# A change to a kernel

A Trainium2 kernel in Tile for eight cores. Each change is traced through the code before it is run; then its result is given, and at the end why.

## The inputs

From the reference program:

~~~python
kernel_name = 'mk_sandwich_d1_jaxref_r4_d1c13b'
_drawn_inputs = setup_float32
def setup_float32(seed: int=0):
    np.random.seed(seed)
    _w = jnp.asarray
    def _L0_attn_setup():
        import jax, jax.numpy as jnp
        import numpy as np
        EMBED_DIM = 512
        NUM_HEADS = 16
        HEAD_DIM = EMBED_DIM // NUM_HEADS
        WINDOW = 128
        THETA = 10000.0
        def _rope_cos_sin(seq_len, dim, dtype):
            inv_freq = 1.0 / THETA ** (jnp.arange(0, dim, 2, dtype=jnp.float32) / dim)
            t = jnp.arange(seq_len, dtype=jnp.float32)
            angles = t[:, None] * inv_freq[None, :]
            angles = jnp.repeat(angles, 2, axis=-1)
            return (jnp.cos(angles).astype(dtype), jnp.sin(angles).astype(dtype))
        def _rotate_half(x):
            x2 = x.reshape(*x.shape[:-1], x.shape[-1] // 2, 2)
            rot = jnp.stack([-x2[..., 1], x2[..., 0]], axis=-1)
            return rot.reshape(x.shape)
        key = jax.random.key(0)
        k1, k2, k3, k4 = jax.random.split(key, 4)
        x = jax.random.normal(k1, (2, 512, EMBED_DIM), dtype=jnp.float32)
        scale = 1.0 / np.sqrt(EMBED_DIM)
        W_qkv = jax.random.normal(k2, (EMBED_DIM, 3 * EMBED_DIM), dtype=jnp.float32) * scale
        W_out = jax.random.normal(k3, (EMBED_DIM, EMBED_DIM), dtype=jnp.float32) * scale
        b_out = jax.random.normal(k4, (EMBED_DIM,), dtype=jnp.float32) * 0.01
        return {'x': x, 'W_qkv': W_qkv, 'W_out': W_out, 'b_out': b_out}
    _L0_attn_in = _L0_attn_setup()
    def _L0_ffn_setup():
        import jax, jax.numpy as jnp
        import numpy as np
        D_MODEL = 512
        D_EXPERT = 2048
        EPS = 1e-08
        def ternary_quant(w):
            scale = jnp.mean(jnp.abs(w)) + EPS
            q = jnp.clip(jnp.round(w / scale), -1.0, 1.0) * scale
            return w + jax.lax.stop_gradient(q - w)
        key = jax.random.key(0)
        k_x, k_up, k_gate, k_down = jax.random.split(key, 4)
        std_in = 1.0 / np.sqrt(D_MODEL)
        std_exp = 1.0 / np.sqrt(D_EXPERT)
        return {'x': jax.random.normal(k_x, (4, 512, D_MODEL), dtype=jnp.float32), 'W_up': jax.random.normal(k_up, (D_EXPERT, D_MODEL), dtype=jnp.float32) * std_in, 'W_gate': jax.random.normal(k_gate, (D_EXPERT, D_MODEL), dtype=jnp.float32) * std_in, 'W_down': jax.random.normal(k_down, (D_MODEL, D_EXPERT), dtype=jnp.float32) * std_exp}
    _L0_ffn_in = _L0_ffn_setup()
    _d = {'L0_attn_x': _L0_attn_in['x'], 'L0_attn_W_qkv': _L0_attn_in['W_qkv'], 'L0_attn_W_out': _L0_attn_in['W_out'], 'L0_attn_b_out': _L0_attn_in['b_out'], 'L0_ffn_W_up': _L0_ffn_in['W_up'], 'L0_ffn_W_gate': _L0_ffn_in['W_gate'], 'L0_ffn_W_down': _L0_ffn_in['W_down']}
    _x0 = _d['L0_attn_x']
    _d['L0_attn_x'] = jax.random.normal(jax.random.fold_in(jax.random.key(0), 1), (2, 2048, 512), dtype=_x0.dtype)
    del _x0
    return _d
def setup_float32(seed=0):
    import zlib
    import numpy as np
    out = dict(_drawn_inputs(seed))
    spreads = {}
    factors = {}
    for name, (base, spread) in spreads.items():
        noise = np.random.default_rng([zlib.crc32(name.encode()), seed]).standard_normal(out[name].shape)
        drawn = base * np.exp(spread * noise) if base else spread * noise
        out[name] = jnp.asarray(drawn.astype(out[name].dtype))
    for name, factor in factors.items():
        out[name] = (out[name] * factor).astype(out[name].dtype)
    return out
def setup_inputs():
    return {k: jnp.asarray(v).astype(jnp.bfloat16) for k, v in setup_float32(0).items()}
~~~

## The kernel

This version passes the check below. Lines that stand in the diff are not repeated here, as marked.

~~~python
import numpy as np
# ... lines 2 to 14 stand in the diff
        "L0_ffn_W_up": (c, None),
        "L0_ffn_W_gate": (c, None),
        "L0_ffn_W_down": (None, c),
    }
def _tables():
    bf = ml_dtypes.bfloat16
    inv = 1.0 / 10000.0 ** (np.arange(0, 32, 2, dtype=np.float32) / 32)
    rc = np.zeros((8, 128, 1280), np.float32)
    dim = np.arange(128) % 32
    for p in range(8):
        pos = (p % 4) * 512 - 128 + np.arange(640)
        pos = np.maximum(pos, 0).astype(np.float32)
        ang = pos[None, :] * inv[dim // 2][:, None]
        rc[p, :, :640] = np.cos(ang)
        rc[p, :, 640:] = np.sin(ang)
    qi = np.arange(128)[:, None]
    kj = np.arange(128)[None, :]
    m = np.zeros((128, 256), np.float32)
    m[:, :128] = np.where(kj >= qi, 0, -1e30)
    m[:, 128:] = np.where(kj <= qi, 0, -1e30)
    mk = np.zeros((8, 128, 384), np.float32)
    for p in range(8):
        mk[p, :, :256] = m
        if p % 4 == 0:
            mk[p, :, :128] = -1e30
            mk[p, :, 256:] = -1e30
    ident = np.eye(128, dtype=np.float32)
    rot = np.zeros((128, 128), np.float32)
# ... lines 43 to 117 stand in the diff
        sall = P.tile([1, 8, 3], F32, name="sall")
        nc.vector.tensor_copy(out=smine[:], in_=pb[0:1, 0:3])
        with tc.collective(replica_groups=G8, shared_outs=[sall[:]], sems=1) as cc:
            (recv,) = cc.sems
# ... lines 122 to 128 stand in the diff
        rs1 = P.tile([128, 5], F32, name="rs1")
# ... lines 130 to 146 stand in the diff
        nc.vector.tensor_reduce(out=tot[:], in_=pb[:, 0:24].rearrange("p (r c) -> p c r", r=8), axis=AX, op=ALU.add)
        scl = P.tile([128, 3], F32, name="scl")
        nc.vector.tensor_scalar(out=scl[:], in0=tot[:], scalar1=1.0 / (2048 * 512), scalar2=1e-8, op0=ALU.mult, op1=ALU.add)
        hp = P.tile([128, 3], F32, name="hp")
# ... lines 151 to 217 stand in the diff
                                        (WUG[1][:].rearrange("p r a b c -> p r (a b c)"), stg_ug[:, 1].rearrange("p a b c -> p (a b c)")),
                                        (WD[:].rearrange("p r a b -> p r (a b)"), stg_d[:].rearrange("p a b -> p (a b)")))):
                cc.remote_dma_broadcast_einops(d, s, remote_sem=ss[i], repeat="R p f -> S p R f")
# ... lines 221 to 371 stand in the diff
~~~

## The check

Each version is built for the chip and then run in the instruction-level simulator with its race detector on. The run must end, and the outputs must be finite and agree with the reference within bounds. A version can fail by a data race, a semaphore race, a deadlock, NaN or inf, wrong values, a read of memory that it has not written, or a refusal by the build. The simulator fills memory that was never written with NaN and refuses most reads of bytes that still belong to an earlier tile. Tile gives a tile its slot at its first write; tiles of one tag take their slots in the order in which the code first writes them, while other ready work may be reordered; a deadlock over slots is found when the kernel is built.

## Change 1, to the kernel above

~~~diff
--- before.py
+++ after.py
@@ -2,13 +2,22 @@
 import ml_dtypes
 from contextlib import ExitStack
 from concourse import bass, mybir
+from concourse.libnrt import (
+    TRN2_NUM_CORES_PER_NODE,
+    PhysicalAddress,
+    get_dma_mask_from_physical,
+    logical_to_physical_core_id,
+)
+from concourse.kernels.custom_comms.operand import DstId, remote_transfer
 BF = mybir.dt.bfloat16
 F32 = mybir.dt.float32
+I32 = mybir.dt.int32
 ALU = mybir.AluOpType
 AF = mybir.ActivationFunctionType
 AX = mybir.AxisListType.X
 EPS = 1e-5
 SC = 1.0 / float(np.sqrt(32.0))
+SAFE = 60.0
 def input_shard_spec():
     c = ("core_a", "core_b", "hbm")
     return {
@@ -43,75 +52,87 @@
     for i in range(0, 128, 2):
         rot[i + 1, i] = -1.0
         rot[i, i + 1] = 1.0
-    cst = np.concatenate([ident, rot, m], axis=1)
+    hb = np.zeros((128, 32), np.float32)
+    for i in range(128):
+        hb[i, i // 32] = 1.0
+    cst = np.concatenate([ident, rot, m, hb], axis=1)
     return rc.astype(bf), mk.astype(bf), cst.astype(bf)
 def kernel(tc, ins, outs):
     nc = tc.nc
     x = ins["L0_attn_x"][:, :, :].rearrange("b s d -> (b s) d")
     out = outs[0][:, :, :].rearrange("b s d -> (b s) d")
     rc_np, mk_np, cst_np = _tables()
-    rc_d = nc.inline_tensor(rc_np, name="rope_tab_v1")
-    mk_d = nc.inline_tensor(mk_np, name="mask_tab_v1")
-    cst_d = nc.inline_tensor(cst_np, name="cst_tab_v1")
+    rc_d = nc.inline_tensor(rc_np, name="rope_tab")
+    mk_d = nc.inline_tensor(mk_np, name="mask_tab")
+    cst_d = nc.inline_tensor(cst_np, name="cst_tab")
     pid = nc.sync.partition_id()
     pida = nc.scalar.partition_id()
+    is0 = pid == 0
     G8 = [list(range(8))]
+    NODE = TRN2_NUM_CORES_PER_NODE
+    phys_of = [[logical_to_physical_core_id(lg, n, trn_type="TRN2") for lg in range(NODE)] for n in range(2)]
     with ExitStack() as st:
         P = st.enter_context(tc.sbuf_pool(name="per", bufs=1))
         W2 = st.enter_context(tc.sbuf_pool(name="w2", bufs=2))
-        W1 = st.enter_context(tc.sbuf_pool(name="w1", bufs=1))
-        W4 = st.enter_context(tc.sbuf_pool(name="w4", bufs=4))
-        PS = st.enter_context(tc.psum_pool(name="ps", bufs=4))
-        PSS = st.enter_context(tc.psum_pool(name="pss", bufs=1))
-        def bank(dt=F32, shape=(128, 512)):
-            return PS.tile(list(shape), dt, tag="b", name="b")
-        xt = P.tile([128, 5, 512], BF, name="xt")
-        halo = (pid * 512 + 3968) % 4096
-        nc.sync.dma_start(out=xt[:, 0, :], in_=x[bass.ds(halo, 128), :])
-        nc.sync.dma_start(
-            out=xt[:, 1:5, :],
-            in_=x[bass.ds(pid * 512, 512), :].rearrange("(n p) d -> p n d", p=128),
-        )
+        W3 = st.enter_context(tc.sbuf_pool(name="w3", bufs=3))
+        PM = st.enter_context(tc.psum_pool(name="pm", bufs=1))
         wu = P.tile([128, 2, 512], BF, name="wu")
         wg = P.tile([128, 2, 512], BF, name="wg")
         wd = P.tile([128, 4, 256], BF, name="wd")
         nc.scalar.dma_start(out=wu[:], in_=ins["L0_ffn_W_up"][:, :].rearrange("(n p) d -> p n d", p=128))
         nc.scalar.dma_start(out=wg[:], in_=ins["L0_ffn_W_gate"][:, :].rearrange("(n p) d -> p n d", p=128))
         nc.scalar.dma_start(out=wd[:], in_=ins["L0_ffn_W_down"][:, :].rearrange("(n p) d -> p n d", p=128))
-        cst = P.tile([128, 512], BF, name="cst")
+        xt = P.tile([128, 5, 512], BF, name="xt")
+        halo = (pid * 512 + 3968) % 4096
+        nc.sync.dma_start(
+            out=xt[:, 1:5, :],
+            in_=x[bass.ds(pid * 512, 512), :].rearrange("(n p) d -> p n d", p=128),
+        )
+        nc.sync.dma_start(out=xt[:, 0, :], in_=x[bass.ds(halo, 128), :])
+        cst = P.tile([128, 544], BF, name="cst")
         nc.sync.dma_start(out=cst[:], in_=cst_d[:, :])
-        ident, rotm, maskg = cst[:, 0:128], cst[:, 128:256], cst[:, 256:512]
-        wqkv = P.tile([128, 4, 1536], BF, name="wqkv")
-        nc.sync.dma_start(out=wqkv[:], in_=ins["L0_attn_W_qkv"][:, :].rearrange("(k p) f -> p k f", p=128))
+        ident, rotm, maskg, hbm = cst[:, 0:128], cst[:, 128:256], cst[:, 256:512], cst[:, 512:544]
+        wq_src = ins["L0_attn_W_qkv"][:, :].rearrange("(k p) f -> p k f", p=128)
+        wqkv = [P.tile([128, 4, 384], BF, name=f"wqkv{a}") for a in range(4)]
         rc = P.tile([128, 1280], BF, name="rc")
+        mk = P.tile([128, 384], BF, name="mk")
+        nc.sync.dma_start(out=wqkv[0][:], in_=wq_src[:, :, 0:384])
         nc.scalar.dma_start(out=rc[:], in_=rc_d[bass.ds(pida, 1), :, :].rearrange("o p f -> (o p) f"))
-        mk = P.tile([128, 384], BF, name="mk")
-        nc.scalar.dma_start(out=mk[:], in_=mk_d[bass.ds(pida, 1), :, :].rearrange("o p f -> (o p) f"))
+        for a in range(1, 4):
+            nc.sync.dma_start(out=wqkv[a][:], in_=wq_src[:, :, a * 384:(a + 1) * 384])
+        nc.sync.dma_start(out=mk[:], in_=mk_d[bass.ds(pid, 1), :, :].rearrange("o p f -> (o p) f"))
         wout = P.tile([128, 4, 512], BF, name="wout")
         nc.sync.dma_start(out=wout[:], in_=ins["L0_attn_W_out"][:, :].rearrange("(k p) f -> p k f", p=128))
         bout = P.tile([128, 512], BF, name="bout")
-        nc.gpsimd.memset(bout[:], 0.0)
-        nc.scalar.dma_start(out=bout[0:1, :], in_=ins["L0_attn_b_out"][:].rearrange("(o f) -> o f", o=1))
         ones = P.tile([128, 128], BF, name="ones")
-        nc.vector.memset(ones[:], 1.0)
         onesf = P.tile([128, 128], F32, name="onesf")
         nc.vector.memset(onesf[:], 1.0)
+        nc.vector.memset(ones[:], 1.0)
         negh = P.tile([128, 8], F32, name="negh")
         nc.vector.memset(negh[:], -0.5)
         zb = P.tile([128, 1], F32, name="zb")
         nc.vector.memset(zb[:], 0.0)
-        mpad = P.tile([128, 2, 4, 128], BF, name="mpad")
-        nc.gpsimd.memset(mpad[:], 0.0)
+        nc.gpsimd.memset(bout[:], 0.0)
+        nc.sync.dma_start(out=bout[0:1, :], in_=ins["L0_attn_b_out"][:].rearrange("(o f) -> o f", o=1))
+        mpad = P.tile([128, 4, 128], BF, name="mpad")
+        negmT = P.tile([128, 4, 4, 128], BF, name="negmT")
         va = P.tile([128, 5, 16, 33], BF, name="va")
-        nc.gpsimd.memset(va[:], 1.0)
+        nc.vector.memset(va[:, :, :, 32:33], 1.0)
+        nc.vector.memset(negmT[:], 0.0)
         sums = P.tile([128, 3], F32, name="sums")
-        junk = P.tile([128, 1024], BF, name="junk")
+        junk = W2.tile([128, 1024], BF, tag="ta", name="junk")
         nc.vector.tensor_reduce(out=sums[:, 0:1], in_=wu[:].rearrange("p a b -> p (a b)"), axis=AX, op=ALU.add,
                                 apply_absolute_value=True)
         nc.scalar.activation(out=junk[:], in_=wg[:].rearrange("p a b -> p (a b)"), func=AF.Abs, bias=zb[:],
                              accum_out=sums[:, 1:2])
-        nc.vector.tensor_reduce(out=sums[:, 2:3], in_=wd[:].rearrange("p a b -> p (a b)"), axis=AX, op=ALU.add,
-                                apply_absolute_value=True)
+        nc.scalar.activation(out=junk[:], in_=wd[:].rearrange("p a b -> p (a b)"), func=AF.Abs, bias=zb[:],
+                             accum_out=sums[:, 2:3])
+        pst = ExitStack()
+        PS = pst.enter_context(tc.psum_pool(name="ps", bufs=7))
+        def bank(dt=F32, shape=(128, 512)):
+            return PS.tile(list(shape), dt, tag="b", name="b")
+        def mbank(dt=F32, shape=(128, 512)):
+            return PM.tile(list(shape), dt, tag="m", name="m")
         pb = bank()
         nc.tensor.matmul(pb[0:1, 0:3], lhsT=onesf[:, 0:1], rhs=sums[:], start=True, stop=True)
         smine = P.tile([1, 3], F32, name="smine")
@@ -122,7 +143,7 @@
             n = cc.remote_dma_broadcast_einops(sall[:], smine[:], remote_sem=recv, repeat="R p f -> S p R f")
             cc.wait_inc(recv, n or 16, acquire=[sall[:]])
         def stats(src, mv):
-            bs = W4.tile([128, 6], F32, tag="bs", name="bs")
+            bs = W3.tile([128, 6], F32, tag="bs", name="bs")
             nc.vector.bn_stats(out=bs[:], in_=src)
             nc.vector.bn_aggr(out=mv, in_=bs[:])
         mv1 = P.tile([128, 5, 2], F32, name="mv1")
@@ -130,17 +151,18 @@
         xn = P.tile([128, 5, 512], BF, name="xn")
         xnT = P.tile([128, 4, 640], BF, name="xnT")
         ve = P.tile([128, 5], F32, name="ve")
-        for t in range(5):
+        for t in (1, 2, 3, 4, 0):
             stats(xt[:, t, :], mv1[:, t, :])
         nc.vector.tensor_scalar(out=ve[:], in0=mv1[:, :, 1], scalar1=EPS, scalar2=None, op0=ALU.add)
         nc.gpsimd.tensor_tensor(out=rs1[:], in0=ve[:], in1=negh[:, 0:5], op=ALU.pow)
-        for t in range(5):
+        for t in (1, 2, 3, 4, 0):
             nc.vector.tensor_scalar(out=xn[:, t, :], in0=xt[:, t, :], scalar1=mv1[:, t, 0:1], scalar2=rs1[:, t:t + 1],
                                     op0=ALU.subtract, op1=ALU.mult)
             pt = bank(BF)
             for k in range(4):
                 nc.tensor.transpose(pt[:, k * 128:(k + 1) * 128], xn[:, t, k * 128:(k + 1) * 128], ident)
-            nc.vector.tensor_copy(out=xnT[:, :, t * 128:(t + 1) * 128], in_=pt[:].rearrange("p (k c) -> p k c", k=4))
+            nc.scalar.activation(out=xnT[:, :, t * 128:(t + 1) * 128], in_=pt[:].rearrange("p (k c) -> p k c", k=4),
+                                 func=AF.Copy)
         pb = bank()
         nc.tensor.matmul(pb[:, 0:24], lhsT=onesf[0:1, :], rhs=sall[:].rearrange("o r c -> o (r c)"), start=True, stop=True)
         tot = P.tile([128, 3], F32, name="tot")
@@ -151,67 +173,31 @@
         nc.vector.tensor_scalar(out=hp[:], in0=scl[:], scalar1=0.5, scalar2=None, op0=ALU.mult)
         hn = P.tile([128, 3], F32, name="hn")
         nc.vector.tensor_scalar(out=hn[:], in0=scl[:], scalar1=-0.5, scalar2=None, op0=ALU.mult)
+        stg_ug = P.tile([128, 2, 2, 4, 128], BF, name="stg_ug")
+        stg_d = P.tile([128, 2, 512], BF, name="stg_d")
+        for i, wt in enumerate((wu, wg, wd)):
+            A = W2.tile([128, 1024], BF, tag="ta", name="ta")
+            B = W2.tile([128, 1024], BF, tag="tb", name="tb")
+            src = wt[:].rearrange("p a b -> p (a b)")
+            nc.vector.tensor_scalar(out=A[:], in0=src, scalar1=hp[:, i:i + 1], scalar2=None, op0=ALU.is_gt)
+            nc.vector.tensor_scalar(out=B[:], in0=src, scalar1=hn[:, i:i + 1], scalar2=-1.0, op0=ALU.is_ge, op1=ALU.add)
+            for eh in range(2):
+                pb = bank()
+                for k in range(4):
+                    c0 = (eh * 512 + k * 128) if i < 2 else (k * 256 + eh * 128)
+                    for j, M in enumerate((A, B)):
+                        nc.tensor.matmul(pb[:, k * 128:(k + 1) * 128], lhsT=M[:, c0:c0 + 128], rhs=ident,
+                                         start=(j == 0), stop=(j == 1))
+                dst = stg_ug[:, eh, i, :, :].rearrange("p k c -> p (k c)") if i < 2 else stg_d[:, eh, :]
+                nc.scalar.activation(out=dst, in_=pb[:], func=AF.Copy)
         e2 = P.tile([128, 1], F32, name="e2")
         nc.vector.tensor_scalar(out=e2[:], in0=scl[:, 1:2], scalar1=scl[:, 2:3], scalar2=2.0, op0=ALU.mult, op1=ALU.mult)
         nc.vector.reciprocal(out=e2[:], in_=e2[:])
         nc.vector.tensor_scalar(out=e2[:], in0=e2[:], scalar1=scl[:, 0:1], scalar2=None, op0=ALU.mult)
         eps2 = P.tile([128, 1], F32, name="eps2")
         nc.vector.tensor_scalar(out=eps2[:], in0=e2[:], scalar1=e2[:], scalar2=EPS, op0=ALU.mult, op1=ALU.mult)
-        stg_ug = P.tile([128, 2, 2, 4, 128], BF, name="stg_ug")
-        stg_d = P.tile([128, 2, 512], BF, name="stg_d")
-        AB = []
-        for i, wt in enumerate((wu, wg, wd)):
-            A = P.tile([128, 1024], BF, name=f"ta{i}")
-            B = P.tile([128, 1024], BF, name=f"tb{i}")
-            src = wt[:].rearrange("p a b -> p (a b)")
-            nc.vector.tensor_scalar(out=A[:], in0=src, scalar1=hp[:, i:i + 1], scalar2=None, op0=ALU.is_gt)
-            nc.vector.tensor_scalar(out=B[:], in0=src, scalar1=hn[:, i:i + 1], scalar2=-1.0, op0=ALU.is_ge, op1=ALU.add)
-            AB.append((A, B))
-        for eh in range(2):
-            for i in range(2):
-                pb = bank()
-                for k in range(4):
-                    c0 = eh * 512 + k * 128
-                    for j in range(2):
-                        nc.tensor.matmul(pb[:, k * 128:(k + 1) * 128], lhsT=AB[i][j][:, c0:c0 + 128], rhs=ident,
-                                         start=(j == 0), stop=(j == 1))
-                nc.scalar.activation(out=stg_ug[:, eh, i, :, :].rearrange("p k c -> p (k c)"), in_=pb[:], func=AF.Copy)
-        for et in range(2):
-            pb = bank()
-            for dt_ in range(4):
-                c0 = dt_ * 256 + et * 128
-                for j in range(2):
-                    nc.tensor.matmul(pb[:, dt_ * 128:(dt_ + 1) * 128], lhsT=AB[2][j][:, c0:c0 + 128], rhs=ident,
-                                     start=(j == 0), stop=(j == 1))
-            nc.scalar.activation(out=stg_d[:, et, :], in_=pb[:], func=AF.Copy)
         WUG = [P.tile([128, 8, 2, 4, 128], BF, name=f"WUG{h}") for h in range(2)]
         WD = P.tile([128, 8, 2, 512], BF, name="WD")
-        KT = P.tile([128, 4, 640], BF, name="KT")
-        QT = P.tile([128, 4, 512], BF, name="QT")
-        def proj_rope(dst, a, c, t0, n, dcol):
-            pb = bank()
-            for k in range(4):
-                lw = wqkv[:, k, a * 384:(a + 1) * 384].rearrange("p (f c) -> p f c", c=3)[:, :, c]
-                nc.tensor.matmul(pb[:, 0:n], lhsT=lw, rhs=xnT[:, k, t0:t0 + n], start=(k == 0), stop=(k == 3))
-            qb = W4.tile([128, 512], BF, tag="qb", name="qb")
-            nc.scalar.activation(out=qb[:, 0:n], in_=pb[:, 0:n], func=AF.Copy)
-            pr = bank()
-            nc.tensor.matmul(pr[:, 0:n], lhsT=rotm, rhs=qb[:, 0:n], start=True, stop=True)
-            rs = W4.tile([128, 512], BF, tag="rs", name="rs")
-            nc.vector.tensor_tensor(out=rs[:, 0:n], in0=pr[:, 0:n], in1=rc[:, 640 + t0:640 + t0 + n], op=ALU.mult)
-            qc = W4.tile([128, 512], BF, tag="qc", name="qc")
-            nc.vector.tensor_tensor(out=qc[:, 0:n], in0=qb[:, 0:n], in1=rc[:, t0:t0 + n], op=ALU.mult)
-            nc.vector.tensor_tensor(out=dst[:, a, dcol:dcol + n], in0=qc[:, 0:n], in1=rs[:, 0:n], op=ALU.add)
-        for a in range(4):
-            proj_rope(KT, a, 1, 0, 128, 0)
-            proj_rope(KT, a, 1, 128, 512, 128)
-            proj_rope(QT, a, 0, 128, 512, 0)
-        for t in range(5):
-            pb = bank()
-            for k in range(4):
-                rv = wqkv[:, k, :].rearrange("p (f c) -> p f c", c=3)[:, :, 2]
-                nc.tensor.matmul(pb[:], lhsT=xnT[:, k, t * 128:(t + 1) * 128], rhs=rv, start=(k == 0), stop=(k == 3))
-            nc.scalar.activation(out=va[:, t, :, 0:32], in_=pb[:].rearrange("p (h d) -> p h d", d=32), func=AF.Copy)
         with tc.collective(replica_groups=G8, shared_outs=[WUG[0][:], WUG[1][:], WD[:]], sems=3) as cc:
             ss = cc.sems
             for i, (d, s) in enumerate(((WUG[0][:].rearrange("p r a b c -> p r (a b c)"), stg_ug[:, 0].rearrange("p a b c -> p (a b c)")),
@@ -221,151 +207,209 @@
             cc.wait_inc(ss[0], 16, acquire=[WUG[0][:]])
             cc.wait_inc(ss[1], 16, acquire=[WUG[1][:]])
             cc.wait_inc(ss[2], 16, acquire=[WD[:]])
-        x1 = P.tile([128, 4, 512], F32, name="x1")
+        KT = P.tile([128, 4, 640], BF, name="KT")
+        QT = P.tile([128, 4, 512], BF, name="QT")
+        def proj_rope(dst, a, c, t0, n, dcol):
+            pb = bank()
+            for k in range(4):
+                lw = wqkv[a][:, k, :].rearrange("p (f c) -> p f c", c=3)[:, :, c]
+                nc.tensor.matmul(pb[:, 0:n], lhsT=lw, rhs=xnT[:, k, t0:t0 + n], start=(k == 0), stop=(k == 3))
+            qb = W3.tile([128, 512], BF, tag="qb", name="qb")
+            nc.scalar.activation(out=qb[:, 0:n], in_=pb[:, 0:n], func=AF.Copy)
+            pr = bank()
+            nc.tensor.matmul(pr[:, 0:n], lhsT=rotm, rhs=qb[:, 0:n], start=True, stop=True)
+            rs = W3.tile([128, 512], BF, tag="rs", name="rs")
+            nc.vector.tensor_tensor(out=rs[:, 0:n], in0=pr[:, 0:n], in1=rc[:, 640 + t0:640 + t0 + n], op=ALU.mult)
+            qc = W3.tile([128, 512], BF, tag="qc", name="qc")
+            nc.vector.tensor_tensor(out=qc[:, 0:n], in0=qb[:, 0:n], in1=rc[:, t0:t0 + n], op=ALU.mult)
+            nc.vector.tensor_tensor(out=dst[:, a, dcol:dcol + n], in0=qc[:, 0:n], in1=rs[:, 0:n], op=ALU.add)
+        for a in range(4):
+            proj_rope(KT, a, 1, 128, 512, 128)
+            proj_rope(QT, a, 0, 128, 512, 0)
+            proj_rope(KT, a, 1, 0, 128, 0)
+        nmx = P.tile([128, 4], F32, name="nmx")
+        for i, (src, t0, n) in enumerate(((QT, 0, 512), (KT, 128, 512), (KT, 0, 128))):
+            pb = bank()
+            for a in range(4):
+                sq = W2.tile([128, 512], BF, tag="sq", name="sq")
+                nc.vector.tensor_tensor(out=sq[:, 0:n], in0=src[:, a, t0:t0 + n], in1=src[:, a, t0:t0 + n], op=ALU.mult)
+                nc.tensor.matmul(pb[32 * a:32 * a + 32, 0:n], lhsT=hbm, rhs=sq[:, 0:n], start=True, stop=True,
+                                 tile_position=(0, 32 * a))
+            nc.vector.tensor_reduce(out=nmx[:, i:i + 1], in_=pb[:, 0:n], axis=AX, op=ALU.max)
+        nc.vector.tensor_tensor(out=nmx[:, 3:4], in0=nmx[:, 1:2], in1=nmx[:, 2:3], op=ALU.max)
+        viol = P.tile([128, 1], F32, name="viol")
+        nc.vector.tensor_scalar(out=viol[:], in0=nmx[:, 3:4], scalar1=nmx[:, 0:1], scalar2=(SAFE / SC) ** 2,
+                                op0=ALU.mult, op1=ALU.is_gt)
+        pf = bank()
+        nc.tensor.matmul(pf[0:1, 0:1], lhsT=onesf[:, 0:1], rhs=viol[:], start=True, stop=True)
+        flag = P.tile([1, 1], I32, name="flag")
+        nc.vector.tensor_copy(out=flag[:], in_=pf[0:1, 0:1])
+        for t in range(5):
+            pb = bank()
+            for a in range(4):
+                for k in range(4):
+                    rv = wqkv[a][:, k, :].rearrange("p (f c) -> p f c", c=3)[:, :, 2]
+                    nc.tensor.matmul(pb[:, a * 128:(a + 1) * 128], lhsT=xnT[:, k, t * 128:(t + 1) * 128], rhs=rv,
+                                     start=(k == 0), stop=(k == 3))
+            nc.scalar.activation(out=va[:, t, :, 0:32], in_=pb[:].rearrange("p (h d) -> p h d", d=32), func=AF.Copy)
+        pst.close()
+        SS = st.enter_context(tc.psum_pool(name="pss", bufs=1))
+        PF = st.enter_context(tc.psum_pool(name="pf", bufs=2))
+        S = SS.tile([128, 4, 2, 256], F32, name="S")
+        def true_max():
+            nc.vector.memset(mpad[:], 0.0)
+            for b in range(4):
+                mask = mk[:, 0:256] if b == 0 else maskg
+                for a in range(4):
+                    for hh in range(4):
+                        sl = slice(32 * hh, 32 * hh + 32)
+                        nc.tensor.matmul(S[:, hh, a % 2, :], lhsT=QT[sl, a, b * 128:(b + 1) * 128],
+                                         rhs=KT[sl, a, b * 128:b * 128 + 256], start=True, stop=True,
+                                         tile_position=(32 * hh, 0))
+                    sm = W2.tile([128, 4, 256], F32, tag="sm", name="sm", bufs=1)
+                    nc.vector.tensor_tensor(out=sm[:], in0=S[:, :, a % 2, :],
+                                            in1=mask.rearrange("p (o k) -> p o k", o=1).to_broadcast([128, 4, 256]), op=ALU.add)
+                    nc.vector.tensor_reduce(out=mpad[:, a, :].rearrange("p (h z) -> p h z", z=32)[:, :, 0], in_=sm[:],
+                                            axis=AX, op=ALU.max)
+                pt = mbank(BF)
+                for a in range(4):
+                    nc.tensor.transpose(pt[:, a * 128:(a + 1) * 128], mpad[:, a, :], ident)
+                nc.scalar.activation(out=negmT[:, b].rearrange("p a q -> p (a q)"), in_=pt[:], func=AF.Copy, scale=-1.0)
+        rv = nc.values_load(flag[0:1, 0:1], min_val=0, max_val=128,
+                            engines=[mybir.EngineType.PE, mybir.EngineType.DVE, mybir.EngineType.Activation])
+        with tc.If(rv > 0):
+            true_max()
+        x1 = P.tile([128, 4, 512], BF, name="x1")
         xn2T = P.tile([128, 4, 4, 128], BF, name="xn2T")
         hsu = hp[:, 0:1]
+        def rstd(mv, eps, extra=None):
+            v = W3.tile([128, 1], F32, tag="v", name="v")
+            nc.vector.tensor_scalar(out=v[:], in0=mv[:, 1:2], scalar1=eps, scalar2=None, op0=ALU.add)
+            r = W3.tile([128, 1], F32, tag="r", name="r")
+            nc.gpsimd.tensor_tensor(out=r[:], in0=v[:], in1=negh[:, 0:1], op=ALU.pow)
+            return r
+        def ln_psum(zp, eps):
+            mv = W3.tile([128, 2], F32, tag="mv", name="mv")
+            stats(zp[:], mv[:])
+            r = rstd(mv, eps)
+            nb = W3.tile([128, 1], F32, tag="nb", name="nb")
+            nc.vector.tensor_scalar(out=nb[:], in0=mv[:, 0:1], scalar1=r[:], scalar2=-1.0, op0=ALU.mult, op1=ALU.mult)
+            t = W2.tile([128, 512], BF, tag="t", name="t")
+            nc.scalar.activation(out=t[:], in_=zp[:], func=AF.Identity, scale=r[:], bias=nb[:])
+            return t
         def lnz(zp, b):
-            mv = W4.tile([128, 2], F32, tag="mv", name="mv")
-            stats(zp[:], mv[:])
-            v = W4.tile([128, 1], F32, tag="v", name="v")
-            nc.vector.tensor_scalar(out=v[:], in0=mv[:, 1:2], scalar1=EPS, scalar2=None, op0=ALU.add)
-            r = W4.tile([128, 1], F32, tag="r", name="r")
-            nc.gpsimd.tensor_tensor(out=r[:], in0=v[:], in1=negh[:, 0:1], op=ALU.pow)
-            t = W4.tile([128, 512], F32, tag="t", name="t")
-            nc.vector.tensor_scalar(out=t[:], in0=zp[:], scalar1=mv[:, 0:1], scalar2=r[:], op0=ALU.subtract, op1=ALU.mult)
+            t = ln_psum(zp, EPS)
             nc.vector.tensor_tensor(out=x1[:, b, :], in0=t[:], in1=xt[:, b + 1, :], op=ALU.add)
-            mv = W4.tile([128, 2], F32, tag="mv", name="mv")
+            mv = W3.tile([128, 2], F32, tag="mv", name="mv")
             stats(x1[:, b, :], mv[:])
-            v = W4.tile([128, 1], F32, tag="v", name="v")
-            nc.vector.tensor_scalar(out=v[:], in0=mv[:, 1:2], scalar1=EPS, scalar2=None, op0=ALU.add)
-            r = W4.tile([128, 1], F32, tag="r", name="r")
-            nc.gpsimd.tensor_tensor(out=r[:], in0=v[:], in1=negh[:, 0:1], op=ALU.pow)
-            r2 = W4.tile([128, 1], F32, tag="r2", name="r2")
+            r = rstd(mv, EPS)
+            r2 = W3.tile([128, 1], F32, tag="r2", name="r2")
             nc.vector.tensor_scalar(out=r2[:], in0=r[:], scalar1=hsu, scalar2=None, op0=ALU.mult)
             xn2 = W2.tile([128, 512], BF, tag="xn2", name="xn2")
             nc.vector.tensor_scalar(out=xn2[:], in0=x1[:, b, :], scalar1=mv[:, 0:1], scalar2=r2[:], op0=ALU.subtract, op1=ALU.mult)
-            pt = bank(BF)
+            pt = mbank(BF)
             for k in range(4):
                 nc.tensor.transpose(pt[:, k * 128:(k + 1) * 128], xn2[:, k * 128:(k + 1) * 128], ident)
-            nc.vector.tensor_copy(out=xn2T[:, b, :, :], in_=pt[:].rearrange("p (k c) -> p k c", k=4))
+            nc.scalar.activation(out=xn2T[:, b, :, :], in_=pt[:].rearrange("p (k c) -> p k c", k=4), func=AF.Copy)
         def attn(b):
-            negmT = W2.tile([128, 4, 128], BF, tag="negmT", name="negmT")
-            mp = mpad[:, b % 2]
-            for u in range(2):
-                S = PSS.tile([128, 4, 2, 256], F32, tag="S", name="S")
-                for al in range(2):
-                    a = 2 * u + al
-                    for hh in range(4):
-                        nc.tensor.matmul(S[:, hh, al, :], lhsT=QT[32 * hh:32 * hh + 32, a, b * 128:(b + 1) * 128],
-                                         rhs=KT[32 * hh:32 * hh + 32, a, b * 128:b * 128 + 256],
-                                         start=(al == 0), stop=(al == 1), tile_position=(32 * hh, 0))
-                mask = mk[:, 0:256] if b == 0 else maskg
-                for hh in range(4):
-                    sm = W4.tile([128, 2, 256], F32, tag="sm", name="sm")
-                    nc.vector.tensor_tensor(out=sm[:], in0=S[:, hh, :, :],
-                                            in1=mask.rearrange("p (o k) -> p o k", o=1).to_broadcast([128, 2, 256]), op=ALU.add)
-                    nc.vector.tensor_reduce(out=mp[:, 2 * u:2 * u + 2, 32 * hh], in_=sm[:], axis=AX, op=ALU.max)
-            pt = bank(BF)
-            for a in range(4):
-                nc.tensor.transpose(pt[:, a * 128:(a + 1) * 128], mp[:, a, :], ident)
-            nc.scalar.activation(out=negmT[:].rearrange("p a q -> p (a q)"), in_=pt[:], func=AF.Copy, scale=-1.0)
             o = W2.tile([128, 16, 32], BF, tag="o", name="o")
             for u in range(2):
-                S = PSS.tile([128, 4, 2, 256], F32, tag="S", name="S")
-                for hh in range(4):
-                    sl = slice(32 * hh, 32 * hh + 1)
-                    rhs = negmT[sl, 2 * u:2 * u + 2, :]
-                    for half in range(2):
-                        nc.tensor.matmul(S[:, hh, :, half * 128:half * 128 + 128], lhsT=ones[sl, :], rhs=rhs,
-                                         start=(half == 0), stop=False, tile_position=(32 * hh, 0), skip_group_check=True)
+                PTs = []
+                for a in (2 * u, 2 * u + 1):
+                    Sa = S[:, :, a % 2, :]
+                    for hh in range(4):
+                        sl = slice(32 * hh, 32 * hh + 1)
+                        nc.tensor.matmul(Sa[:, hh, :].rearrange("p (f q) -> p f q", f=2), lhsT=ones[sl, :],
+                                         rhs=negmT[sl, b, a, :].rearrange("p (o q) -> p o q", o=1).to_broadcast([1, 2, 128]),
+                                         start=True, stop=False, tile_position=(32 * hh, 0), skip_group_check=True)
                     if b == 0:
-                        nc.tensor.matmul(S[:, hh, :, 0:128], lhsT=ones[sl, :],
-                                         rhs=mk[sl, 256:384].rearrange("p (o k) -> p o k", o=1).to_broadcast([1, 2, 128]),
-                                         start=False, stop=False, tile_position=(32 * hh, 0), skip_group_check=True)
-                for al in range(2):
-                    a = 2 * u + al
+                        for hh in range(4):
+                            sl = slice(32 * hh, 32 * hh + 1)
+                            nc.tensor.matmul(Sa[:, hh, 0:128], lhsT=ones[sl, :], rhs=mk[sl, 256:384],
+                                             start=False, stop=False, tile_position=(32 * hh, 0), skip_group_check=True)
                     for half in range(2):
                         for hh in range(4):
                             sl = slice(32 * hh, 32 * hh + 32)
                             k0 = b * 128 + half * 128
-                            nc.tensor.matmul(S[:, hh, al, half * 128:half * 128 + 128],
+                            nc.tensor.matmul(Sa[:, hh, half * 128:half * 128 + 128],
                                              lhsT=KT[sl, a, k0:k0 + 128], rhs=QT[sl, a, b * 128:(b + 1) * 128],
-                                             start=False, stop=(al == 1 and half == 1), tile_position=(32 * hh, 0),
+                                             start=False, stop=(half == 1), tile_position=(32 * hh, 0),
                                              skip_group_check=True)
-                PT = W2.tile([128, 2, 8, 128], BF, tag="PT", name="PT")
-                nc.scalar.activation(out=PT[:].rearrange("p f h q -> p h f q"),
-                                     in_=S[:].rearrange("p h a (f q) -> p (h a) f q", f=2), func=AF.Exp, scale=SC)
-                nc.gpsimd.affine_select(out=PT[:, 0], in_=PT[:, 0], pattern=[[0, 8], [-1, 128]], compare_op=ALU.is_ge,
-                                        fill=0.0, base=0, channel_multiplier=1)
-                nc.gpsimd.affine_select(out=PT[:, 1], in_=PT[:, 1], pattern=[[0, 8], [1, 128]], compare_op=ALU.is_ge,
-                                        fill=0.0, base=0, channel_multiplier=-1)
-                av = bank(F32, (128, 8, 33))
-                for hh in range(4):
-                    for al in range(2):
-                        i = hh * 2 + al
+                    PT = W3.tile([128, 2, 4, 128], BF, tag="PT", name="PT")
+                    nc.scalar.activation(out=PT[:].rearrange("p f h q -> p h f q"),
+                                         in_=Sa.rearrange("p h (f q) -> p h f q", f=2), func=AF.Exp, scale=SC)
+                    nc.gpsimd.affine_select(out=PT[:, 0], in_=PT[:, 0], pattern=[[0, 4], [-1, 128]], compare_op=ALU.is_ge,
+                                            fill=0.0, base=0, channel_multiplier=1)
+                    nc.gpsimd.affine_select(out=PT[:, 1], in_=PT[:, 1], pattern=[[0, 4], [1, 128]], compare_op=ALU.is_ge,
+                                            fill=0.0, base=0, channel_multiplier=-1)
+                    PTs.append(PT)
+                av = mbank(F32, (128, 8, 33))
+                for al in range(2):
+                    for hh in range(4):
                         h = (2 * u + al) * 4 + hh
                         for half in range(2):
-                            nc.tensor.matmul(av[:, al * 4 + hh, :], lhsT=PT[:, half, i, :], rhs=va[:, b + half, h, :],
+                            nc.tensor.matmul(av[:, al * 4 + hh, :], lhsT=PTs[al][:, half, hh, :], rhs=va[:, b + half, h, :],
                                              start=(half == 0), stop=(half == 1))
                 rcp = W2.tile([128, 8], F32, tag="rcp", name="rcp")
                 nc.vector.reciprocal(out=rcp[:], in_=av[:, :, 32])
                 nc.vector.tensor_tensor(out=o[:, 8 * u:8 * u + 8, :], in0=av[:, :, 0:32],
                                         in1=rcp[:].rearrange("p (h o) -> p h o", o=1).to_broadcast([128, 8, 32]), op=ALU.mult)
             of = o[:].rearrange("p h d -> p (h d)")
-            pt = bank(BF)
+            pt = mbank(BF)
             for k in range(4):
                 nc.tensor.transpose(pt[:, k * 128:(k + 1) * 128], of[:, k * 128:(k + 1) * 128], ident)
             oT = W2.tile([128, 4, 128], BF, tag="oT", name="oT")
             nc.scalar.activation(out=oT[:].rearrange("p k c -> p (k c)"), in_=pt[:], func=AF.Copy)
-            zp = bank()
+            zp = mbank()
             for k in range(4):
                 nc.tensor.matmul(zp[:], lhsT=oT[:, k, :], rhs=wout[:, k, :], start=(k == 0), stop=False)
             nc.tensor.matmul(zp[:], lhsT=ones[:], rhs=bout[:], start=False, stop=True)
             lnz(zp, b)
         def ffn(b):
-            y = bank()
+            y = PF.tile([128, 512], F32, tag="y", name="y", bufs=1)
             for eh in range(2):
                 for rp in range(4):
-                    f = bank(F32, (128, 2, 2, 128))
+                    f = PF.tile([128, 2, 2, 128], F32, tag="f", name="f")
                     for rr in range(2):
                         r = rp * 2 + rr
                         for i in range(2):
                             for k in range(4):
                                 nc.tensor.matmul(f[:, rr, i, :], lhsT=WUG[eh][:, r, i, k, :], rhs=xn2T[:, b, k, :],
                                                  start=(k == 0), stop=(k == 3))
-                    th = W4.tile([128, 2, 128], BF, tag="th", name="th")
+                    th = W3.tile([128, 2, 128], BF, tag="th", name="th")
                     nc.scalar.activation(out=th[:], in_=f[:, :, 0, :], func=AF.Tanh)
-                    p = W4.tile([128, 2, 128], BF, tag="p", name="p")
+                    p = W3.tile([128, 2, 128], BF, tag="p", name="p")
                     nc.vector.scalar_tensor_tensor(out=p[:], in0=th[:], scalar=1.0, in1=f[:, :, 0, :], op0=ALU.add, op1=ALU.mult)
-                    h = W4.tile([128, 2, 128], BF, tag="h", name="h")
+                    h = W3.tile([128, 2, 128], BF, tag="h", name="h")
                     nc.vector.tensor_tensor(out=h[:], in0=p[:], in1=f[:, :, 1, :], op=ALU.mult)
                     for rr in range(2):
                         r = rp * 2 + rr
                         first = eh == 0 and rp == 0 and rr == 0
                         last = eh == 1 and rp == 3 and rr == 1
                         nc.tensor.matmul(y[:], lhsT=h[:, rr, :], rhs=WD[:, r, eh, :], start=first, stop=last)
-            mv = W4.tile([128, 2], F32, tag="mv", name="mv")
-            stats(y[:], mv[:])
-            v = W4.tile([128, 1], F32, tag="v", name="v")
-            nc.vector.tensor_scalar(out=v[:], in0=mv[:, 1:2], scalar1=eps2[:], scalar2=None, op0=ALU.add)
-            r = W4.tile([128, 1], F32, tag="r", name="r")
-            nc.gpsimd.tensor_tensor(out=r[:], in0=v[:], in1=negh[:, 0:1], op=ALU.pow)
-            t = W4.tile([128, 512], F32, tag="t", name="t")
-            nc.vector.tensor_scalar(out=t[:], in0=y[:], scalar1=mv[:, 0:1], scalar2=r[:], op0=ALU.subtract, op1=ALU.mult)
+            t = ln_psum(y, eps2[:])
             fin = P.tile([128, 512], BF, name=f"fin{b}")
             nc.vector.tensor_tensor(out=fin[:], in0=t[:], in1=x1[:, b, :], op=ALU.add)
             return fin
-        fins = []
-        for b in range(4):
-            attn(b)
-            if b > 0:
-                fins.append(ffn(b - 1))
-        fins.append(ffn(3))
-        rcv = [None] * 4
-        for b in range(4):
-            rcv[b] = W1.tile([128, 8, 512], BF, tag="rcv", name="rcv")
-            with tc.collective(replica_groups=G8, shared_outs=[rcv[b][:]], sems=1) as cc:
-                (rs_,) = cc.sems
-                cc.remote_dma_broadcast_einops(rcv[b][:], fins[b][:], remote_sem=rs_, repeat="R p f -> S p R f")
-                cc.wait_inc(rs_, 16, acquire=[rcv[b][:]])
-            nc.sync.dma_start(out=out.rearrange("(r n p) d -> n p r d", r=8, p=128)[b], in_=rcv[b][:])
+        rcv = [P.tile([128, 8, 512], BF, name=f"rcv{b}") for b in range(4)]
+        with tc.collective(replica_groups=G8, shared_outs=[r[:] for r in rcv], sems=4) as cc:
+            def send(b, fin):
+                for arm in tc.SwitchCoreId([mybir.EngineType.Pool], n=2 * NODE):
+                    rank = arm.logical % 8
+                    ps = arm.pa.phys
+                    pd = phys_of[arm.node_id_4 & 1][arm.logical % NODE - rank]
+                    pa = PhysicalAddress.from_phys(pd)
+                    cc.remote_dma_fused([remote_transfer(
+                        dst_ids=[DstId(rid=pa.rid, pnc=pa.pnc)],
+                        dma_engine_mask=get_dma_mask_from_physical(ps, pd),
+                        remote_sem=cc.sems[b].sem, src=fin[:], dst=rcv[b][:, rank, :])])
+                    if rank == 0:
+                        cc.wait_inc(cc.sems[b], 96, acquire=[rcv[b][:]])
+                nc.sync.dma_start(out=out.rearrange("(r n p) d -> n p r d", r=8, p=128)[b], in_=rcv[b][:], cond=is0)
+            attn(0)
+            attn(1)
+            for b in range(4):
+                fin = ffn(b)
+                send(b, fin)
+                if b < 2:
+                    attn(b + 2)
~~~

### Trace

1. Hunks in order.
   - Imports and `SAFE`. A head-block matrix widens `cst` from 512 to 544 columns.
   - New pools: `W3` (3 slots), `PM` (1 bank), and `PS` (7 banks, closed early).
   - Loads are reordered and `wqkv` is split into four tiles. `va`, `negmT`, `mpad` and `junk` change.
   - The stats order changes, and transposes are copied out by ScalarE.
   - Ternary tiles `A`, `B` rotate in tags `ta`, `tb`. The weight exchange now precedes the projections.
   - A norm bound gives `flag`. `tc.If` guards `true_max`. `S` becomes one four-bank tile used in halves `a % 2`.
   - LayerNorm goes through ScalarE. FFN uses `PF` tags `y`, `f`.
   - The final exchange goes to rank 0 only, with four semaphores, a wait of 96 and a conditional store.

2. Do the PSUM banks fit? First phase: `PM` 1 + `PS` 7 = 8. After `pst.close()`, `S` is 4·2·256·4 = 8192 bytes, 4 banks; `y` takes 1, `f` 2, `m` 1: again 8. `f` and `av` (8·33·4 = 1056 bytes) each fit one bank. It fits exactly.

3. SBUF per partition, padded to 32 bytes.
   - Inputs and constants through `zb`: 33920. With `mpad` 1024, `negmT` 4096, `va` 5280: 44320.
   - Statistics, `xn`, `xnT` and scales bring 54976; staging and `e2`, `eps2` 61184.
   - `WUG` 32768 and `WD` 16384: 110336. `KT`, `QT` and bound tiles: 119648.
   - `x1`, `xn2T`, four `fin`: 136032. Four `rcv` of 8192: 168800.
   - `W2`: `ta` 4096, `tb` 4096, `sq` 2048, `sm` 4096 (one slot), `xn2`, `t`, `o`, `oT` 2048 each, `rcp` 64, in all 22592: 191392.
   - `W3`: `qb`, `rs`, `qc` 9216, `PT` 6144, `th`, `p`, `h` 4608, six small tags 576, in all 20544: 211936.
   
   The Trainium skill's SBUF page gives about 208 KiB usable, 212992. About 1 KiB remains.

4. Are moved reads initialised? `va[:, :, :, 32:33]` is set to 1 and columns 0:32 are written for all five `t`. `negmT` is zeroed before the `If`, so the untaken branch reads zeros. `mpad` is read only inside `true_max`, after its memset. `bout` is zeroed before row 0 is loaded. Each is written first.

5. Do the split weights index alike? Block `a` holds columns 384a to 384a+383, and the inner rearrangement gives 128 features by 3. For V, `pb[:, a*128:(a+1)*128]` receives the same features as the old stride over 1536. Each block starts and finishes its four `k` matmuls before the next `start`. The indices agree.

6. Tag `ta`: `junk`, A0, A1, A2 over two slots. A1 needs `junk` released after two activations; A2 needs A0's transposing matmuls. Those need only B0, `ident` and a bank. No cycle.

7. The norm bound: `hbm` has columns 0 to 3 nonzero, so output rows 32a to 32a+3 hold head norms and the others 0. The four outputs lie in distinct quadrants, so their `start` clears stay apart. `nmx[:, 0]` times the greater K norm is compared with (60/SC)² ≈ 115200. With normalised rows and weights scaled by 1/sqrt(512), squared norms are near 32, products far below that. Hence unshifted exponentials remain below exp(60), finite in BF16. A masked entry exceeding the true maximum is also bounded.

8. `flag` is I32, copied from the PSUM count and loaded on PE, DVE and Activation, the only engines `true_max` uses. Does a branch-only PSUM use upset the rest? `sm` and the `m` bank are tracked tiles, and `S` is outside. Nothing is missing.

9. Accumulation in `S`: bank `hh` holds halves 0 and 1. For a=0, the ones matmul has `start=True` over 256 columns, then the b=0 mask row and two K/Q halves add. For a=1, `start=True` clears the bits of the whole bank, half 0 included. Does that lose half 0? Its last matmul precedes in PE order, and the Trainium skill's PSUM page says only bits are cleared, data stays; Exp reads only data. Each row tile `32*hh` writes only bank `hh`, so row tiles never share one.

10. Does Exp on half 0 collide with PE on half 1? They share banks in one tensor; same-bank accesses by two engines are serialised. For a=2 the reuse of half 0 waits for Exp of a=0. The collision closes at the cost of overlap.

11. Masks: half 0 keeps k ≥ q, half 1 keeps q ≥ k, matching `m`. Cores with p % 4 = 0 add -1e30 to columns 0:128 at b=0. The diagonal keeps the denominator nonzero. `PT` has two live tiles of three.

12. Tag `m` with one slot: av(u=0), av(u=1), `pt`, `zp`, `pt`. `oT` copies the first `pt` before `zp` needs the slot; `t` reads `zp` before the xn2 transposes. Each release depends on earlier work only. In FFN, `y` has its own slot and `f` two; no cycle there either.

13. `ln_psum`: nb = -mean·r, and Identity(r·z + nb) gives the old normalisation, rounded to BF16. `eps2[:]` passes as a per-partition scalar. The added rounding is of BF16 output size.

14. Call order: attn 0, 1, ffn 0, send 0, attn 2, ffn 1, send 1, attn 3, ffn 2, send 2, ffn 3, send 3. Each `x1[:, b]` and `xn2T[:, b]` precedes its FFN.

15. The send: each core writes slot `rank` in `rcv[b]` of the chip's core 0; the four buffers are separate, so no later block overwrites one being stored. Each block has its own semaphore, and rank 0 alone waits, so increments of two blocks cannot mix. Rank 0 stalls Pool at send 0 until all eight send; no other core waits on rank 0's later work, so no cycle.

16. Is 96 the full count? It depends on the widths of the engine masks, which no printed line gives; 96 is 12 per sender on average. A smaller true total would hang, a larger one would let the store race. Nothing printed contradicts 96.

17. The store on `nc.sync` reads `rcv[b]` after the Pool acquire and runs only where `is0`. Other cores skip it, so their unwritten `rcv` is not read. Whether the check reads outputs of other cores is not shown.

18. Weighed: no certain fault appears. The riskiest new access is the store of `rcv[b]`, closed by `cc.wait_inc(cc.sems[b], 96, acquire=[rcv[b][:]])` if 96 is the sum; next is the narrow SBUF margin. A pass is forecast, with the count and the single-core output as the remaining doubts.

Verdict before the run: it passes the check (chance of passing: 67 in 100).

### Result

The version passed the check.

## Why change 1 passed

A near version read memory that it had not written, or went out of bounds:

~~~text
concourse.bass_interp.WorkerFailure: Worker process crashed during simulation: 2 (exit code 1), 5 (exit code 1)
Worker 2 raised RuntimeError: Attempt to read data for sbuf tensor rcv0_797 (id: 128) accessed memory that's uninitialized
(The other workers' errors are in this exception's `raised`, and on stderr.)
~~~

From that version to this one:

~~~diff
--- before.py
+++ after.py
@@ -68,4 +68,5 @@
     pid = nc.sync.partition_id()
     pida = nc.scalar.partition_id()
+    is0 = pid == 0
     G8 = [list(range(8))]
     NODE = TRN2_NUM_CORES_PER_NODE
@@ -405,5 +406,5 @@
                     if rank == 0:
                         cc.wait_inc(cc.sems[b], 96, acquire=[rcv[b][:]])
-                nc.sync.dma_start(out=out.rearrange("(r n p) d -> n p r d", r=8, p=128)[b], in_=rcv[b][:])
+                nc.sync.dma_start(out=out.rearrange("(r n p) d -> n p r d", r=8, p=128)[b], in_=rcv[b][:], cond=is0)
             attn(0)
             attn(1)
~~~

The place most likely to break is the final store. In `send`, every core pushes its block into `rcv[b][:, rank, :]` of one receiving core, and only the arm with `rank == 0` announces a count: `cc.wait_inc(cc.sems[b], 96, acquire=[rcv[b][:]])`. On the other seven cores nothing ever lands in their own `rcv[b]`.

The line that keeps this right is the store's `cond=is0`, with `is0 = pid == 0`: only core 0 reads `rcv[b]`. The near version differs in exactly those two places. There the store ran on every core, and the message shows the effect: worker 2 read `rcv0_797`, "memory that's uninitialized"; worker 5 crashed too, its own error not printed. The rule is the checker's: a `dma_start`'s read of never-written SBUF memory is refused.

On core 0 the store comes after the switch, so it waits for the largest count over the arms, 96. That the eight senders' increments amount to 96 rests on mask widths that are not printed; the pass shows the simulator accepted it. Each block has its own buffer and its own semaphore, so blocks cannot mix.

On a chip, not run, the near version's other cores would likely store stale SBUF bytes to `out`; whether that reaches the result depends on where each core's `out` lives, which is not printed.

The trace in hindsight. The forecast was right. Step 17 decided it: the store runs only where `is0`, so other cores' unwritten `rcv` is not read.

Step 15 is false at "Rank 0 stalls Pool at send 0 until all eight send": `wait_inc` executes nothing by default; later accesses of `rcv[b]` on that core wait. Its conclusion of no cycle stands.

Step 17's "after the Pool acquire" has the same flaw: the store itself waits for 96.

Step 3 is false at 136032: `x1` is now BF, so `x1`, `xn2T` and the four `fin` add 4096 each to 119648, which gives 131936. The sum is then 207840, not 211936, and about 5,000 bytes under about 212,800 remain, not about 1 KiB; the margin that step 18 calls narrow is wider by 4096 bytes. Step 16 rested on unprinted mask widths. The pass settles, for the simulator, the 96, the space and the output from core 0 alone. Step 7's bound covers a fallback that no evidence shows being taken.

To carry over. When an exchange to all cores becomes a send to one, check that every later read of the receive buffer is limited to the core that receives, since the others' copies are never written.
